# Gate stage of the fused cross-attention kernel: x-parts saved to SBUF and seeded into PSUM by ScalarE, with step order, final transpose banks and engine schedules rearranged

A Trainium2 kernel in raw Bass, reviewed for correctness before it was run.

## The reference

~~~python
import numpy as np
import jax
import jax.numpy as jnp
def _softmax(x, axis=-1):
    return jax.nn.softmax(x, axis=axis)
def _gelu(x):
    return jax.nn.gelu(x, approximate=True)
def _silu(x):
    return jax.nn.silu(x)
def _sigmoid(x):
    return jax.nn.sigmoid(x)
def _layernorm(x, axis=-1, eps=1e-05):
    m = jnp.mean(x, axis=axis, keepdims=True)
    v = jnp.var(x, axis=axis, keepdims=True)
    return (x - m) / jnp.sqrt(v + eps)
def _scatter_add(tgt, idx, src, axis=0):
    return tgt.at[idx].add(src)
def _segment_sum(src, seg, n):
    return jax.ops.segment_sum(src, seg, n)
kernel_name = 'mk_xattn_seq_d1_seqx_r2_aae670'
def setup_inputs(seed: int=0):
    np.random.seed(seed)
    _w = jnp.asarray
    def _rec_inputs():
        import jax
        import jax.numpy as jnp
        _rk = jax.random.key(seed)
        x = -0.000125 + 0.9999 * jax.random.normal(jax.random.fold_in(_rk, 1), (8, 100, 1024), jnp.float32)
        _lenS = 100 - jax.random.randint(jax.random.fold_in(_rk, 7), (8,), 0, max(1, 100 // 4) + 1, jnp.int32)
        _lenS2 = 722 - jax.random.randint(jax.random.fold_in(_rk, 8), (8,), 0, max(1, 722 // 4) + 1, jnp.int32)
        _ctx_1024P = jax.random.normal(jax.random.fold_in(_rk, 11), (8, 16, 512), jnp.float32)
        _ctx_1024c = jax.random.dirichlet(jax.random.fold_in(_rk, 511), 0.3 * jnp.ones((16,), jnp.float32), (8, 722))
        _ctx_1024t = jnp.einsum('bsk,bkd->bsd', _ctx_1024c, _ctx_1024P)
        _ctx_1024t = _ctx_1024t * jax.lax.rsqrt(jnp.mean(jnp.square(_ctx_1024t)) + 1e-12) * 0.953939
        ctx_1024 = 4.13588e-05 + 0.999923 * (_ctx_1024t + 0.3 * jax.random.normal(jax.random.fold_in(_rk, 611), (8, 722, 512), jnp.float32))
        return (x, ctx_1024)
    x, ctx_1024 = _rec_inputs()
    def _L0_xattn_setup():
        import jax, jax.numpy as jnp
        import numpy as np
        EPS = 1e-06
        def _rmsnorm(x, w):
            var = jnp.mean(jnp.square(x), axis=-1, keepdims=True)
            return x * jax.lax.rsqrt(var + EPS) * w
        key = jax.random.key(seed)
        ks = jax.random.split(key, 6)
        B, N, M = (4, 2048, 1024)
        d_model, memory_dim = (1024, 512)
        hidden_states = jax.random.normal(ks[0], (B, N, d_model), dtype=jnp.float32)
        memory = jax.random.normal(ks[1], (B, M, memory_dim), dtype=jnp.float32)
        W_mem = jax.random.normal(ks[2], (d_model, memory_dim), dtype=jnp.float32) / np.sqrt(memory_dim)
        W_gate = jax.random.normal(ks[3], (d_model, 2 * d_model), dtype=jnp.float32) / np.sqrt(2 * d_model)
        b_gate = jax.random.normal(ks[4], (d_model,), dtype=jnp.float32) * 0.01
        norm_w = jnp.ones((d_model,), dtype=jnp.float32)
        return {'hidden_states': hidden_states, 'memory': memory, 'W_mem': W_mem, 'W_gate': W_gate, 'b_gate': b_gate, 'norm_w': norm_w}
    _L0_xattn_all = _L0_xattn_setup()
    _L0_xattn_in = {k: v for k, v in _L0_xattn_all.items() if k in ('W_mem', 'W_gate', 'b_gate', 'norm_w')}
    del _L0_xattn_all
    return {'x': x, 'ctx_1024': ctx_1024, 'L0_xattn_W_mem': _L0_xattn_in['W_mem'], 'L0_xattn_W_gate': _L0_xattn_in['W_gate'], 'L0_xattn_b_gate': _L0_xattn_in['b_gate'], 'L0_xattn_norm_w': _L0_xattn_in['norm_w']}
def reference(x, ctx_1024, L0_xattn_W_mem, L0_xattn_W_gate, L0_xattn_b_gate, L0_xattn_norm_w):
    import jax
    import jax.numpy as jnp
    def _L0_xattn_ref(hidden_states, memory, W_mem, W_gate, b_gate, norm_w):
        import jax, jax.numpy as jnp
        import numpy as np
        EPS = 1e-06
        def _rmsnorm(x, w):
            var = jnp.mean(jnp.square(x), axis=-1, keepdims=True)
            return x * jax.lax.rsqrt(var + EPS) * w
        D = hidden_states.shape[-1]
        memory_proj = jnp.einsum('bme,de->bmd', memory, W_mem)
        scores = jnp.einsum('bnd,bmd->bnm', hidden_states, memory_proj) / jnp.sqrt(jnp.float32(D))
        attn = jax.nn.softmax(scores, axis=-1)
        memory_context = jnp.einsum('bnm,bmd->bnd', attn, memory_proj)
        gate_input = jnp.concatenate([hidden_states, memory_context], axis=-1)
        gate = jax.nn.sigmoid(jnp.einsum('bnf,df->bnd', gate_input, W_gate) + b_gate)
        fused = hidden_states + gate * memory_context
        return _rmsnorm(fused, norm_w)
    x = _L0_xattn_ref(x, ctx_1024, L0_xattn_W_mem, L0_xattn_W_gate, L0_xattn_b_gate, L0_xattn_norm_w)
    return x
_drawn_inputs = setup_inputs
def setup_inputs(seed=0):
    import zlib
    import numpy as np
    out = dict(_drawn_inputs(seed))
    spreads = {'L0_xattn_norm_w': (1.0, 0.2)}
    factors = {'L0_xattn_b_gate': 50.344}
    for name, (base, spread) in spreads.items():
        noise = np.random.default_rng([zlib.crc32(name.encode()), seed]).standard_normal(out[name].shape)
        drawn = base * np.exp(spread * noise) if base else spread * noise
        out[name] = jnp.asarray(drawn.astype(out[name].dtype))
    for name, factor in factors.items():
        out[name] = (out[name] * factor).astype(out[name].dtype)
    return out
~~~

## The kernel before

This version passed the check below.

Parts that the change does not touch are left out, as marked.

~~~python
from contextlib import ExitStack
import concourse.bass as bass
from concourse import mybir
B, N, D = 8, 100, 1024
M, C = 722, 512
P = 128
R = B * N
H = R // 2
KD, KC = D // P, C // P
MT = M // P
ML = M - MT * P
MH = M // 2
BANK = 512
WB = KD * P
EPS = 1e-6
WARM_UP = 27
FIRST, CHUNK = 512, 96
ROWS2 = (R - FIRST) // CHUNK
J_MEM = 0
J_GX = J_MEM + KD // 2
J_MC = J_GX + KD
J_G2 = J_MC + KD // 2
STEPS = [(0, 0, FIRST), (0, FIRST, R)] + [(t, 0, FIRST) for t in range(1, KD)] \
    + [(t, FIRST, R) for t in range(1, KD)]
LAST = len(STEPS) - 1
END0 = STEPS.index((KD - 1, 0, FIRST))
W_HOME = (2, 6, 0, 3, 4, 5, 1, 2)
SPLIT_AT = {n: n + 2 for n in range(KD - 2)}
def build(nc, xT, ctxT, ctxN, w_mem, w_gate_x, w_mem_t, w_gate_mc, b_gate, norm_w, outT, out_rows):
    F32, F32R = mybir.dt.float32, mybir.dt.float32r
    ALU, ACT, AX = mybir.AluOpType, mybir.ActivationFunctionType, mybir.AxisListType
    top = ExitStack()
    with top:
        def sb(scope, name, shape, dt=F32):
            return scope.enter_context(nc.sbuf_tensor(name, shape, dt))
        def sem(name):
            return top.enter_context(nc.semaphore(name))
# ... lines 38 to 80 left out
        q_flat = [a.rearrange("p k r -> p (k r)") for a in (q_hi, q_lo)]
        for i in range(3):
            w_hi.append(q_flat[0][:, i * WB:(i + 1) * WB])
            w_lo.append(q_flat[1][:, i * WB:(i + 1) * WB])
        w_hi.append(sb(top, "w_hi3", [P, WB], F32R))
        w_lo.append(sb(top, "w_lo3", [P, WB], F32R))
        row_out = x_again.rearrange("p k r -> p (k r)")[0:CHUNK, 0:ROWS2 * D]
        ps = top.enter_context(nc.psum_tensor("ps", [P, 8 * BANK], F32))
        def bank(i, cols, rows=P, at=0):
            return ps[0:rows, i * BANK + at:i * BANK + at + cols]
        scores = ps[0:N, 0:2 * (BANK + 1)].rearrange("p (h m) -> p h m", h=2)[:, :, 0:MH]
        GXB, PTB, PTB5, PCB = 2, 4, 5, 6
        G2B, RIB, GLB = 4, 3, 7
        def late_mean(i, n=1):
            return bank(6, n, CHUNK, 8 + i)
        def gate_bank(n):
            r0, r1 = STEPS[n][1:]
            return bank(G2B + n % 2, r1 - r0) if n < LAST else bank(GLB, r1 - r0, P, r0 - FIRST)
        x_in = [sem(f"x_in{k}") for k in range(KD)]
        x_second_in, second_hi_done, second_lo_done = sem("x_second_in"), sem("second_hi_done"), sem("second_lo_done")
        x_first_in, w_first_in = sem("x_first_in"), [sem(f"w_first_in{i}") for i in range(2)]
        w_in = [sem(f"w_in{s}") for s in range(2)]
        ct_in = [sem(f"ct_in{s}") for s in range(2)]
        cn_in = [sem(f"cn_in{s}") for s in range(2)]
        const_in = sem("const_in")
        xa_in = sem("xa_in")
        stored = sem("stored")
        x_hi_done, x_lo_done = sem("x_hi_done"), sem("x_lo_done")
        w_hi_done, w_lo_done = sem("w_hi_done"), sem("w_lo_done")
        first_hi_done, first_lo_done = sem("first_hi_done"), sem("first_lo_done")
# ... lines 111 to 122 left out
        mc_made = sem("mc_made")
        gate_made = sem("gate_made")
        mean_made = sem("mean_made")
        consts_set, idle_work_set = sem("consts_set"), sem("idle_work_set")
        ident_zeroed = sem("ident_zeroed")
        qb_copied = sem("qb_copied")
        top_found, neg_top_set = sem("top_found"), sem("neg_top_set")
        exp_done = sem("exp_done")
        inv_set = sem("inv_set")
        pc_scaled = sem("pc_scaled")
        gx_saved = sem("gx_saved")
        mc_saved = sem("mc_saved")
        gate_summed = sem("gate_summed")
        gate_done = sem("gate_done")
        gated, fused = sem("gated"), sem("fused")
        squared, weighted = sem("squared"), sem("weighted")
        summed = sem("summed")
        mean_copied = sem("mean_copied")
        rooted, late_rooted = sem("rooted"), sem("late_rooted")
        diag_done = sem("diag_done")
        inv_made = sem("inv_made")
        mean_w_set = sem("mean_w_set")
        late_mean_made = sem("late_mean_made")
        late_squared = sem("late_squared")
        turned = sem("turned")
# ... lines 148 to 155 left out
        def _(sp):
            def load_x(k):
                sp.dma_start(acc[:, k, :], xT[k * P:(k + 1) * P, :]).then_inc(x_in[k], 16)
            def load_w(j, src, slot):
                if not isinstance(j, int) or j >= 2:
                    sp.wait_ge(w_lo_done, j - 1)
                sp.dma_start(w_stage[:, slot, :], src).then_inc(w_in[slot], 16)
            def load_ctxT(b, first=False):
                for s in range(2):
                    if not first:
                        sp.wait_ge(ct_lo_done, 2 * b - 1 + s)
                    sp.dma_start(ct_stage[:, 2 * s:2 * s + 2, :],
                                 ct_rows[bass.ds(b * C + s * 2 * P, 2 * P), :]
                                 .rearrange("(k p) m -> p k m", p=P)).then_inc(ct_in[s], 16)
            def load_ctx(b, first=False):
                if not first:
                    sp.wait_ge(cn_lo_done, 2 * b - 1)
# ... lines 173 to 178 left out
                sp.dma_start(cn_stage[0:ML, MT, :],
                             cn_rows[bass.ds(b * M + MT * P, ML), :]).then_inc(cn_in[1], 16)
            sp.dma_start(acc[:, 0, 0:H], xT[0:P, 0:H]).then_inc(x_first_in, 16)
            for i in range(2):
                cols = slice(i * C // 2, (i + 1) * C // 2)
                sp.dma_start(w_stage[:, 0, cols], w_mem[0][:, cols]).then_inc(w_first_in[i], 16)
            sp.dma_start(acc[:, 0, H:R], xT[0:P, H:R]).then_inc(x_in[0], 16)
            sp.dma_start(w_stage[:, 0, C:WB], w_mem[0][:, C:WB]).then_inc(w_in[0], 16)
            sp.dma_start(acc[:, 1, 0:H], xT[P:2 * P, 0:H]).then_inc(x_second_in, 16)
            sp.dma_start(acc[:, 1, H:R], xT[P:2 * P, H:R]).then_inc(x_in[1], 16)
            load_x(2)
            load_w(1, w_mem[1], 1)
# ... lines 191 to 202 left out
            load_w(J_GX + 1, w_gate_x[1], 1)
            def ahead(b, slot):
                load_w(J_GX + 2 + b, wgx_rows[bass.ds((b + 2) * P, P), :], slot)
                load_ctxT(b + 1)
# ... lines 207 to 222 left out
            for k in range(0, KD, 2):
                sp.wait_ge(out_done, k + 2)
                sp.dma_start(out_v[:, k:k + 2, :], acc[:, k:k + 2, 0:FIRST]).then_inc(stored, 16)
            for i in range(ROWS2):
                sp.wait_ge(row_left, i + 1)
                sp.wait_ge(row_right, i + 1)
                sp.dma_start(out_rows[i * CHUNK:(i + 1) * CHUNK, :],
                             row_out[:, i * D:(i + 1) * D]).then_inc(stored, 16)
            sp.wait_ge(stored, 16 * (KD // 2 + ROWS2))
        @block.tensor
        def _(pe):
            def three(outs, weight, stream, first, last, onto=False):
                (wh, wl), done = weight, None
                for wgt, part in ((wh, 0), (wh, 1), (wl, 0)):
# ... lines 237 to 240 left out
                return done
            def w_tile(slot, i):
                return w_hi[slot][:, i * P:(i + 1) * P], w_lo[slot][:, i * P:(i + 1) * P]
            def halves(hi, lo, k):
                return [(hi[:, k, h * H:(h + 1) * H], lo[:, k, h * H:(h + 1) * H]) for h in range(2)]
            pe.wait_ge(idle_work_set, 1)
            for _ in range(WARM_UP):
                nc.tensor.matmul(bank(7, P), idle_work[:, :], idle_work[:, :], start=True, stop=True)
            for k in range(KD):
# ... lines 250 to 279 left out
                if not last_k:
                    for c in range(KC):
                        done = three([bank(c, H), bank(c + 4, H)], w_tile(k // 2 % 2, k % 2 * 4 + c),
                                     halves(act_hi, act_lo, k), False, False)
                else:
                    for h in range(2):
                        for c in range(KC):
                            done = three([bank(c + 4 * h, H)], w_tile(k // 2 % 2, k % 2 * 4 + c),
                                         halves(act_hi, act_lo, k)[h:h + 1], False, True)
                            if (h, c) != (1, KC - 1):
                                done.then_inc(q_made, 1)
                if k % 2 == 1:
                    done.then_inc(w_used, 1)
            def gate_x(slot, k0, k1, keep):
                for k in range(k0, k1):
                    if keep:
                        outs = [bank(GXB, FIRST), bank(GLB, R - FIRST)]
                        stream = [(act_hi[:, k, r0:r1], act_lo[:, k, r0:r1]) for r0, r1 in ((0, FIRST), (FIRST, R))]
                    else:
                        outs, stream = [bank(GXB, H), bank(GXB + 1, H)], halves(act_hi, act_lo, k)
                    last = three(outs, w_tile(slot, k), stream, k == 0, k == KD - 1)
                return last
            def step(b, slot, cuts, keep=False):
                def fill(i):
                    if cuts[i] < cuts[i + 1]:
                        last = gate_x(slot, cuts[i], cuts[i + 1], keep)
                        if cuts[i + 1] == KD:
                            last.then_inc(w_used, 1)
                if cuts[1] > 0:
                    pe.wait_ge(w_lo_done, J_GX + 1 + b)
                    fill(0)
                pe.wait_ge(ct_lo_done, 2 * b + 2)
                pe.wait_ge(qb_copied, 2 * b + 2)
                for h in range(2):
                    at = h * (MH - 1)
                    for k in range(KC):
                        for lhs, rhs, part in ((qb_hi, ct_hi, 0), (qb_hi, ct_lo, 1), (qb_lo, ct_hi, 2)):
                            done = nc.tensor.matmul(bank(h, MH + 1, N), lhs[:, k, :],
                                                    rhs[:, k, at:at + MH + 1],
# ... lines 319 to 321 left out
                if cuts[1] == 0:
                    pe.wait_ge(w_lo_done, J_GX + 1 + b)
                    pe.wait_ge(gx_saved, 2 * b)
                fill(1)
                pe.wait_ge(exp_done, b + 1)
# ... lines 327 to 340 left out
                done.then_inc(pc_made, 1)
                fill(3)
                pe.wait_ge(pc_scaled, b + 1)
                for c in range(KC):
                    done = nc.tensor.transpose(bank(PTB5, N, P, c * N), pc[:, c * P:(c + 1) * P],
                                               ident[0:N, 0:N])
                done.then_inc(pcT_made, 1)
            pe.wait_ge(consts_set, 1)
            pe.wait_ge(q_lo_done, KC)
            step(0, 0, (0, 2, 5, 7, KD))
            CUTS = (0, 0, 4, 7, KD)
            step(1, 1, CUTS)
            with pe.Fori(1, B // 2 - 1) as i:
                step(2 * i, 0, CUTS)
                step(2 * i + 1, 1, CUTS)
            step(B - 2, 0, CUTS)
            step(B - 1, 1, CUTS, keep=True)
            def mc_block(q, slot, free, first_tile=0):
                pe.wait_ge(w_lo_done, J_MC + 1 + q)
                for u in range(first_tile, 2):
                    if free:
                        pe.wait_ge(mc_saved, 2 * q + u - 1)
                    for k in range(KC):
                        done = three([bank(2 * u, H), bank(2 * u + 1, H)], w_tile(slot, u * KC + k),
                                     halves(q_hi, q_lo, k), k == 0, k == KC - 1)
                    done.then_inc(mc_made, 1)
            pe.wait_ge(w_lo_done, J_MC + 1)
            for h in range(2):
                pe.wait_ge(at_lo_done, B // 2 if h == 0 else B)
                for k in range(KC):
                    done = three([bank(h, H)], w_tile(0, k), [halves(q_hi, q_lo, k)[h]], k == 0, k == KC - 1)
            done.then_inc(mc_made, 1)
            pe.wait_ge(gx_saved, 2 * B - 1)
            mc_block(0, 0, False, first_tile=1)
            mc_block(1, 1, True)
            mc_block(2, 0, True)
            mc_block(3, 1, True)
            def gate_mc(n, after=None, work=None):
                t, r0, r1 = STEPS[n]
                pe.wait_ge(w_lo_done, J_G2 + 1 + t)
                if 2 <= n < LAST:
                    pe.wait_ge(gate_summed, n - 1)
                for k in range(KD):
                    if n == 0:
                        pe.wait_ge(mc_lo_done, k + 1)
                    done = three([gate_bank(n)], w_tile(W_HOME[t], k), [(act_hi[:, k, r0:r1], act_lo[:, k, r0:r1])],
                                 k == 0 and n < LAST, k == KD - 1, onto=n == LAST)
                    if k == after:
                        work()
                done.then_inc(gate_made, 1)
            def mean_first():
                pe.wait_ge(summed, END0 + 1)
                for i in range(FIRST // P):
                    done = nc.tensor.matmul(bank(6, 1, P, i), square_sum[:, i * P:(i + 1) * P], mean_w[:, :],
                                            start=True, stop=True)
                done.then_inc(mean_made, 1)
            def inverse():
                pe.wait_ge(diag_done, FIRST // P)
                for i in range(FIRST // P):
                    done = nc.tensor.matmul(bank(RIB, P, P, i * P), ones[:, :], rms_diag[:, i, :],
                                            start=True, stop=True)
                done.then_inc(inv_made, 1)
            def late_sums(i):
                at = FIRST + i * CHUNK
                return square_sum[:, at:at + CHUNK]
            def turn(i, t0, t1):
                at = FIRST + i * CHUNK
                for t in range(t0, t1):
                    done = nc.tensor.transpose(bank(2 * i + t // 4, P, CHUNK, t % 4 * P), acc[:, t, at:at + CHUNK],
                                               ident[:, :])
                return done
            for n in range(END0 + 2):
                gate_mc(n)
            gate_mc(END0 + 2, 4, mean_first)
            gate_mc(END0 + 3, 4, inverse)
            for n in range(END0 + 4, LAST + 1):
                gate_mc(n)
            pe.wait_ge(weighted, LAST)
            turn(0, 0, KD - 1)
            pe.wait_ge(out_done, KD)
            turn(1, 0, KD - 1)
            turn(2, 0, KD - 1)
            pe.wait_ge(summed, LAST)
            pe.wait_ge(late_squared, 1)
            for i in range(ROWS2):
                nc.tensor.matmul(late_mean(i), late_sums(i), mean_w[:, :], start=True, stop=False)
                done = nc.tensor.matmul(late_mean(i), square[:, LAST % 2, i * CHUNK:(i + 1) * CHUNK], mean_w[:, :],
                                        start=False, stop=True)
            done.then_inc(late_mean_made, 1)
            pe.wait_ge(weighted, LAST + 1)
            for i in range(ROWS2):
                turn(i, KD - 1, KD).then_inc(turned, 1)
        @block.scalar
        def _(act):
            def split_w(j, slot, free=None, home=None):
                act.wait_ge(w_in[slot], 8 * (j - slot) + 16)
                if free is not None:
                    act.wait_ge(*free)
                elif not isinstance(j, int) or j >= 2:
                    act.wait_ge(w_used, j - 1)
                home = slot if home is None else home
                nc.scalar.activation(w_hi[home][:, :], w_stage[:, slot, :], ACT.Copy).then_inc(w_hi_done, 1)
            def split_x(k):
                act.wait_ge(x_in[k], 16)
                nc.scalar.activation(act_hi[:, k, :], acc[:, k, :], ACT.Copy).then_inc(x_hi_done, 1)
            def split_ctxT(b):
                if not isinstance(b, int) or b > 0:
                    act.wait_ge(scores_made, 2 * b)
                for s in range(2):
                    act.wait_ge(ct_in[s], 16 * b + 16)
                    nc.scalar.activation(ct_hi[:, 2 * s:2 * s + 2, :], ct_stage[:, 2 * s:2 * s + 2, :],
                                         ACT.Copy).then_inc(ct_hi_done, 1)
            def split_ctx(b, part):
                if part == 0:
                    if not isinstance(b, int) or b > 0:
                        act.wait_ge(pc_made, b)
                    act.wait_ge(cn_in[0], 16 * b + 16)
                    nc.scalar.activation(cn_hi[:, 0:3, :], cn_stage[:, 0:3, :], ACT.Copy).then_inc(cn_hi_done, 1)
                else:
                    act.wait_ge(cn_in[1], 32 * b + 32)
                    nc.scalar.activation(cn_hi[:, 3:MT, :], cn_stage[:, 3:MT, :], ACT.Copy)
                    nc.scalar.activation(cn_hi[0:ML, MT, :], cn_stage[0:ML, MT, :],
                                         ACT.Copy).then_inc(cn_hi_done, 1)
            act.wait_ge(x_first_in, 16)
            nc.scalar.activation(act_hi[:, 0, 0:H], acc[:, 0, 0:H], ACT.Copy).then_inc(first_hi_done, 1)
            for i in range(2):
                cols = slice(i * C // 2, (i + 1) * C // 2)
                act.wait_ge(w_first_in[i], 16)
                nc.scalar.activation(w_hi[0][:, cols], w_stage[:, 0, cols], ACT.Copy).then_inc(first_hi_done, 1)
            act.wait_ge(x_in[0], 16)
            nc.scalar.activation(act_hi[:, 0, H:R], acc[:, 0, H:R], ACT.Copy).then_inc(x_hi_done, 1)
            act.wait_ge(w_in[0], 16)
            nc.scalar.activation(w_hi[0][:, C:WB], w_stage[:, 0, C:WB], ACT.Copy).then_inc(w_hi_done, 1)
            act.wait_ge(x_second_in, 16)
            nc.scalar.activation(act_hi[:, 1, 0:H], acc[:, 1, 0:H], ACT.Copy).then_inc(second_hi_done, 1)
            act.wait_ge(x_in[1], 16)
            nc.scalar.activation(act_hi[:, 1, H:R], acc[:, 1, H:R], ACT.Copy).then_inc(x_hi_done, 1)
            split_x(2)
            split_w(1, 1)
# ... lines 480 to 490 left out
            def copy_q(b):
                nc.scalar.activation(qb_hi[:, :, :], q_hi[:, :, bass.ds(b * N, N)].bitcast(F32),
                                     ACT.Copy).then_inc(qb_copied, 1)
            for h in range(2):
                for c in range(KC):
# ... lines 496 to 499 left out
                    nc.scalar.activation(q_hi[:, c, h * H:(h + 1) * H], bank(c + 4 * h, H),
                                         ACT.Copy).then_inc(q_hi_done, 1)
                if h == 0:
                    act.wait_ge(q_hi_done, KC)
                    copy_q(0)
            act.wait_ge(q_hi_done, 2 * KC)
            def save_gate(b):
                nc.scalar.activation(acc[:, bass.ds(b, 1), 0:H].rearrange("p k r -> p (k r)"), bank(GXB, H),
                                     ACT.Copy).then_inc(gx_saved, 1)
            def step(b, slot, more):
                act.wait_ge(neg_top_set, b + 1)
# ... lines 511 to 519 left out
                nc.scalar.activation(pt_hi[:, 0:MT, :], bank(PTB, MT * N).rearrange("p (t n) -> p t n", n=N),
                                     ACT.Copy)
                nc.scalar.activation(pt_hi[0:ML, MT, :], bank(PTB5, N, ML, KC * N), ACT.Copy).then_inc(pt_hi_done, 1)
                if more:
                    split_ctxT(b + 1)
                act.wait_ge(pc_made, b + 1)
                act.wait_ge(inv_set, b + 1)
                nc.scalar.activation(pc[:, :], bank(PCB, C, N), ACT.Copy,
                                     scale=row_inv[:, :]).then_inc(pc_scaled, 1)
                act.wait_ge(pcT_made, b + 1)
                if more:
                    save_gate(b)
                nc.scalar.activation(q_hi[:, :, bass.ds(b * N, N)],
                                     bank(PTB5, KC * N).rearrange("p (c n) -> p c n", n=N),
                                     ACT.Copy).then_inc(at_hi_done, 1)
                if not more:
                    act.wait_ge(w_used, J_GX + 1 + b)
                    nc.scalar.activation(acc[:, b, 0:FIRST], bank(GXB, FIRST), ACT.Copy).then_inc(gx_saved, 1)
                if more:
                    split_ctx(b + 1, 0)
            step(0, 0, True)
            step(1, 1, True)
            with act.Fori(1, B // 2 - 1) as i:
                step(2 * i, 0, True)
                step(2 * i + 1, 1, True)
            step(B - 2, 0, True)
            step(B - 1, 1, False)
            split_w(J_MC + 1, 1)
            act.wait_ge(const_in, 32)
            nc.scalar.activation(table_probe[:, :], bias_t[:, 0:1], ACT.Sigmoid)
            def mc_tile(k, u):
# ... lines 551 to 554 left out
                nc.scalar.activation(mc[:, bass.ds(k, 1), :].rearrange("p k (h r) -> p (k h) r", h=2), src,
                                     ACT.Copy).then_inc(mc_saved, 1)
            def split_gate_w(t):
                if t < 2:
# ... lines 559 to 562 left out
                    free = (gate_made, 2)
                split_w(J_G2 + t, t % 2, free, W_HOME[t])
            for q in range(KD // 2):
                mc_tile(2 * q, 0)
                mc_tile(2 * q + 1, 1)
                if q < 2:
                    split_w(J_MC + 2 + q, q, (mc_made, 2 * q + 2))
                else:
                    split_gate_w(q - 2)
            def sigmoid(n):
                t, r0, r1 = STEPS[n]
                part = gate[:, n % 2, 0:r1 - r0]
                if n < LAST:
                    act.wait_ge(gate_summed, n + 1)
                else:
                    act.wait_ge(gate_made, n + 1)
                nc.scalar.activation(part, part if n < LAST else gate_bank(n), ACT.Sigmoid,
                                     bias=bias_t[:, t:t + 1]).then_inc(gate_done, 1)
            def weigh(n):
                t, r0, r1 = STEPS[n]
                nc.scalar.activation(acc[:, t, r0:r1], acc[:, t, r0:r1], ACT.Copy,
                                     scale=norm_t[:, t:t + 1]).then_inc(weighted, 1)
            def finish(n):
                t, r0, r1 = STEPS[n]
                act.wait_ge(fused, n + 1)
                if n >= 2:
                    act.wait_ge(summed, n - 1)
                nc.scalar.activation(square[:, n % 2, 0:r1 - r0], acc[:, t, r0:r1], ACT.Square).then_inc(squared, 1)
                act.wait_ge(squared, n + 1)
                weigh(n)
            for n in range(LAST + 1):
                if n in SPLIT_AT:
                    split_gate_w(SPLIT_AT[n])
                if n == END0 + 1 or n == LAST:
                    finish(n - 1)
                    sigmoid(n)
                else:
                    sigmoid(n)
                    if n > 0:
                        finish(n - 1)
            act.wait_ge(late_squared, 1)
            weigh(LAST)
            for i in range(ROWS2):
                act.wait_ge(late_rooted, 1)
                act.wait_ge(turned, i + 1)
                nc.scalar.activation(row_out[:, i * D:i * D + BANK], bank(2 * i, BANK, CHUNK), ACT.Copy,
                                     scale=rms_late[:, i:i + 1]).then_inc(row_left, 1)
        @block.vector
        def _(dve):
            def minus(out, whole, hi):
                return nc.vector.tensor_tensor(out, whole, hi.bitcast(F32), ALU.subtract)
            def split_w(j, slot, home=None):
                dve.wait_ge(w_hi_done, j + 1)
                home = slot if home is None else home
                minus(w_lo[home][:, :], w_stage[:, slot, :], w_hi[home][:, :]).then_inc(w_lo_done, 1)
            def split_x(k):
                dve.wait_ge(x_hi_done, k + 1)
                minus(act_lo[:, k, :], acc[:, k, :], act_hi[:, k, :]).then_inc(x_lo_done, 1)
            def split_ctxT(b):
                for s in range(2):
                    dve.wait_ge(ct_hi_done, 2 * b + s + 1)
                    minus(ct_lo[:, 2 * s:2 * s + 2, :], ct_stage[:, 2 * s:2 * s + 2, :],
                          ct_hi[:, 2 * s:2 * s + 2, :]).then_inc(ct_lo_done, 1)
            def split_ctx(b, part):
                dve.wait_ge(cn_hi_done, 2 * b + part + 1)
                if part == 0:
                    minus(cn_lo[:, 0:3, :], cn_stage[:, 0:3, :], cn_hi[:, 0:3, :]).then_inc(cn_lo_done, 1)
                else:
                    minus(cn_lo[:, 3:MT, :], cn_stage[:, 3:MT, :], cn_hi[:, 3:MT, :])
                    minus(cn_lo[0:ML, MT, :], cn_stage[0:ML, MT, :], cn_hi[0:ML, MT, :]).then_inc(cn_lo_done, 1)
            nc.vector.memset(idle_work[:, :], 0.0).then_inc(idle_work_set, 1)
            dve.wait_ge(first_hi_done, 1)
            minus(act_lo[:, 0, 0:H], acc[:, 0, 0:H], act_hi[:, 0, 0:H]).then_inc(first_lo_done, 1)
            for i in range(2):
                cols = slice(i * C // 2, (i + 1) * C // 2)
                dve.wait_ge(first_hi_done, i + 2)
                minus(w_lo[0][:, cols], w_stage[:, 0, cols], w_hi[0][:, cols]).then_inc(first_lo_done, 1)
            dve.wait_ge(x_hi_done, 1)
            minus(act_lo[:, 0, H:R], acc[:, 0, H:R], act_hi[:, 0, H:R]).then_inc(x_lo_done, 1)
            dve.wait_ge(w_hi_done, 1)
            minus(w_lo[0][:, C:WB], w_stage[:, 0, C:WB], w_hi[0][:, C:WB]).then_inc(w_lo_done, 1)
            dve.wait_ge(second_hi_done, 1)
            minus(act_lo[:, 1, 0:H], acc[:, 1, 0:H], act_hi[:, 1, 0:H]).then_inc(second_lo_done, 1)
            dve.wait_ge(x_hi_done, 2)
            minus(act_lo[:, 1, H:R], acc[:, 1, H:R], act_hi[:, 1, H:R]).then_inc(x_lo_done, 1)
            split_x(2)
            split_w(1, 1)
# ... lines 650 to 660 left out
            def copy_q(b):
                nc.vector.tensor_copy(qb_lo[:, :, :], q_lo[:, :, bass.ds(b * N, N)]).then_inc(qb_copied, 1)
            for h in range(2):
                for c in range(KC):
# ... lines 665 to 670 left out
            dve.wait_ge(q_lo_done, 2 * KC)
            def save_gate(b):
                dve.wait_ge(w_used, J_GX + 1 + b)
                nc.vector.tensor_copy(acc[:, bass.ds(b, 1), H:R].rearrange("p k r -> p (k r)"),
                                      bank(GXB + 1, H)).then_inc(gx_saved, 1)
            def step(b, slot, more):
                for h in range(2):
                    dve.wait_ge(scores_made, 2 * b + h + 1)
                    nc.vector.reduce_max(top_score[:, h:h + 1], bank(h, MH + 1, N), AX.X).then_inc(top_found, 1)
                dve.wait_ge(top_found, 2 * b + 2)
                nc.vector.tensor_scalar(neg_top[:, :], top_score[:, 0:1], top_score[:, 1:2],
# ... lines 682 to 685 left out
                dve.wait_ge(exp_done, b + 1)
                nc.vector.reciprocal(row_inv[:, :], row_sum[:, :]).then_inc(inv_set, 1)
                dve.wait_ge(pt_hi_done, b + 1)
                minus(pt_lo[:, 0:MT, :], bank(PTB, MT * N).rearrange("p (t n) -> p t n", n=N), pt_hi[:, 0:MT, :])
# ... lines 690 to 709 left out
            dve.wait_ge(mc_made, 1)
            nc.vector.memset(mean_w[:, :], 1.0 / D).then_inc(mean_w_set, 1)
            nc.vector.memset(ones[:, :], 1.0).then_inc(mean_w_set, 1)
            nc.vector.memset(minus_half[:, :], -0.5).then_inc(mean_w_set, 1)
            nc.vector.memset(square_sum[:, :], 0.0).then_inc(mean_w_set, 1)
            def mc_tile(k, u):
                dve.wait_ge(mc_saved, k + 1)
# ... lines 717 to 728 left out
            dve.wait_ge(xa_in, 16)
            def sum_squares(n):
                rows = square_sum[:, slice(*STEPS[n][1:])]
                dve.wait_ge(squared, n + 1)
                if n > 0:
                    dve.wait_ge(summed, n)
                nc.vector.tensor_tensor(rows, rows, square[:, n % 2, 0:rows.shape[1]], ALU.add).then_inc(summed, 1)
            def gate_sum(n):
                t, r0, r1 = STEPS[n]
                dve.wait_ge(gate_made, n + 1)
                nc.vector.tensor_tensor(gate[:, n % 2, 0:r1 - r0], gate_bank(n), acc[:, t, r0:r1],
                                        ALU.add).then_inc(gate_summed, 1)
            def gate_times(n):
                t, r0, r1 = STEPS[n]
                part = gate[:, n % 2, 0:r1 - r0]
                dve.wait_ge(gate_done, n + 1)
                nc.vector.tensor_tensor(part, part, mc[:, t, r0:r1], ALU.mult).then_inc(gated, 1)
            def fuse(n):
                t, r0, r1 = STEPS[n]
                dve.wait_ge(gated, n + 1)
                nc.vector.tensor_tensor(acc[:, t, r0:r1], gate[:, n % 2, 0:r1 - r0], x_again[:, t, r0:r1],
                                        ALU.add).then_inc(fused, 1)
            def diagonals():
                dve.wait_ge(rooted, 1)
                for i in range(FIRST // P):
                    nc.vector.tensor_scalar(rms_diag[:, i, :], ident[:, :], rms[:, i:i + 1], None,
                                            ALU.mult).then_inc(diag_done, 1)
            def output(k):
                rows = acc[:, k, 0:FIRST]
                nc.vector.tensor_tensor(rows, rows, bank(RIB, FIRST), ALU.mult).then_inc(out_done, 1)
            for n in range(END0 + 1):
                gate_sum(n)
                if n in SPLIT_AT:
                    split_gate_w(SPLIT_AT[n])
                gate_times(n)
                if n > 0:
                    sum_squares(n - 1)
                fuse(n)
            sum_squares(END0)
            gate_sum(END0 + 1)
            gate_times(END0 + 1)
            fuse(END0 + 1)
            dve.wait_ge(mean_made, 1)
            nc.vector.tensor_scalar(rms[:, :], bank(6, FIRST // P), EPS, None, ALU.add).then_inc(mean_copied, 1)
            diagonals()
            gate_sum(END0 + 2)
            sum_squares(END0 + 1)
            gate_times(END0 + 2)
            fuse(END0 + 2)
            done = 0
            for n in range(END0 + 3, LAST):
                gate_sum(n)
                sum_squares(n - 1)
                gate_times(n)
                fuse(n)
                if n == END0 + 3:
                    dve.wait_ge(weighted, END0 + 1)
                    dve.wait_ge(inv_made, 1)
                while done < min(KD, 2 * (n - END0 - 2)):
                    output(done)
                    done += 1
            sum_squares(LAST - 1)
            gate_times(LAST)
            fuse(LAST)
            part = acc[:, KD - 1, FIRST:R]
            dve.wait_ge(fused, LAST + 1)
            nc.vector.tensor_tensor(square[:, LAST % 2, 0:R - FIRST], part, part, ALU.mult).then_inc(late_squared, 1)
            dve.wait_ge(late_mean_made, 1)
            nc.vector.tensor_scalar(rms_late[:, :], late_mean(0, ROWS2), EPS, None, ALU.add).then_inc(mean_copied, 1)
            for i in range(ROWS2):
                dve.wait_ge(late_rooted, 1)
                dve.wait_ge(turned, i + 1)
                nc.vector.tensor_scalar(row_out[:, i * D + BANK:(i + 1) * D], bank(2 * i + 1, BANK, CHUNK),
                                        rms_late[:, i:i + 1], None, ALU.mult).then_inc(row_right, 1)
        @block.gpsimd
        def _(pool):
            nc.gpsimd.memset(ident[:, :], 0.0).then_inc(ident_zeroed, 1)
            pool.wait_ge(ident_zeroed, 1)
            nc.gpsimd.affine_select(out=ident[:, :], in_=ident[:, :], compare_op=ALU.not_equal, fill=1.0,
                                    base=0, pattern=[[-1, P]], channel_multiplier=1).then_inc(consts_set, 1)
            pool.wait_ge(mean_w_set, 4)
            pool.wait_ge(mean_copied, 1)
            nc.gpsimd.tensor_tensor(rms[:, :], rms[:, :], minus_half[:, :], ALU.pow).then_inc(rooted, 1)
            pool.wait_ge(mean_copied, 2)
            nc.gpsimd.tensor_tensor(rms_late[:, :], rms_late[:, :], minus_half[0:CHUNK, 0:ROWS2],
                                    ALU.pow).then_inc(late_rooted, 1)
def kernel(x, ctx_1024, L0_xattn_W_mem, L0_xattn_W_gate, L0_xattn_b_gate, L0_xattn_norm_w):
# ... lines 816 to 833 left out
    args = [nc.dram_tensor(k, v.shape, mybir.dt.from_np(v.dtype), kind="ExternalInput").ap()
            for k, v in arrays.items()]
    out = nc.dram_tensor("outT", (D, FIRST), mybir.dt.float32, kind="ExternalOutput").ap()
    out_rows = nc.dram_tensor("out_rows", (R - FIRST, D), mybir.dt.float32, kind="ExternalOutput").ap()
# ... lines 838 to 841 left out
~~~

## The change

The gate pre-activation is x·Wx plus mc·Wmc. The change keeps the x-part of all eight column tiles in `acc`, lets ScalarE copy it into the gate's PSUM bank ahead of time, and has TensorE accumulate the second product onto it, so the sigmoid reads PSUM directly and VectorE loses most of its `gate_sum` adds. The first two steps become full 512-column steps, so that both gate banks have been written in full before anything is accumulated onto a seed. Bank 7 no longer holds a kept gate, so the last batch joins the PE loop and the final transposes use bank 7 in place of bank 5.

~~~diff
--- before.py
+++ after.py
@@ -15,13 +15,14 @@
 EPS = 1e-6
 WARM_UP = 27
 FIRST, CHUNK = 512, 96
 ROWS2 = (R - FIRST) // CHUNK
+TURN = ((0, 1), (2, 7), (4, 3))
 J_MEM = 0
 J_GX = J_MEM + KD // 2
 J_MC = J_GX + KD
 J_G2 = J_MC + KD // 2
-STEPS = [(0, 0, FIRST), (0, FIRST, R)] + [(t, 0, FIRST) for t in range(1, KD)] \
+STEPS = [(0, 0, FIRST), (1, 0, FIRST), (0, FIRST, R)] + [(t, 0, FIRST) for t in range(2, KD)] \
     + [(t, FIRST, R) for t in range(1, KD)]
 LAST = len(STEPS) - 1
 END0 = STEPS.index((KD - 1, 0, FIRST))
 W_HOME = (2, 6, 0, 3, 4, 5, 1, 2)
@@ -89,14 +90,14 @@
         def bank(i, cols, rows=P, at=0):
             return ps[0:rows, i * BANK + at:i * BANK + at + cols]
         scores = ps[0:N, 0:2 * (BANK + 1)].rearrange("p (h m) -> p h m", h=2)[:, :, 0:MH]
         GXB, PTB, PTB5, PCB = 2, 4, 5, 6
-        G2B, RIB, GLB = 4, 3, 7
+        G2B, RIB = 4, 3
         def late_mean(i, n=1):
             return bank(6, n, CHUNK, 8 + i)
         def gate_bank(n):
             r0, r1 = STEPS[n][1:]
-            return bank(G2B + n % 2, r1 - r0) if n < LAST else bank(GLB, r1 - r0, P, r0 - FIRST)
+            return bank(G2B + n % 2, r1 - r0)
         x_in = [sem(f"x_in{k}") for k in range(KD)]
         x_second_in, second_hi_done, second_lo_done = sem("x_second_in"), sem("second_hi_done"), sem("second_lo_done")
         x_first_in, w_first_in = sem("x_first_in"), [sem(f"w_first_in{i}") for i in range(2)]
         w_in = [sem(f"w_in{s}") for s in range(2)]
@@ -131,9 +132,9 @@
         inv_set = sem("inv_set")
         pc_scaled = sem("pc_scaled")
         gx_saved = sem("gx_saved")
         mc_saved = sem("mc_saved")
-        gate_summed = sem("gate_summed")
+        gate_summed, seeded = sem("gate_summed"), sem("seeded")
         gate_done = sem("gate_done")
         gated, fused = sem("gated"), sem("fused")
         squared, weighted = sem("squared"), sem("weighted")
         summed = sem("summed")
@@ -289,21 +290,17 @@
                             if (h, c) != (1, KC - 1):
                                 done.then_inc(q_made, 1)
                 if k % 2 == 1:
                     done.then_inc(w_used, 1)
-            def gate_x(slot, k0, k1, keep):
+            def gate_x(slot, k0, k1):
                 for k in range(k0, k1):
-                    if keep:
-                        outs = [bank(GXB, FIRST), bank(GLB, R - FIRST)]
-                        stream = [(act_hi[:, k, r0:r1], act_lo[:, k, r0:r1]) for r0, r1 in ((0, FIRST), (FIRST, R))]
-                    else:
-                        outs, stream = [bank(GXB, H), bank(GXB + 1, H)], halves(act_hi, act_lo, k)
-                    last = three(outs, w_tile(slot, k), stream, k == 0, k == KD - 1)
+                    last = three([bank(GXB, H), bank(GXB + 1, H)], w_tile(slot, k),
+                                 halves(act_hi, act_lo, k), k == 0, k == KD - 1)
                 return last
-            def step(b, slot, cuts, keep=False):
+            def step(b, slot, cuts):
                 def fill(i):
                     if cuts[i] < cuts[i + 1]:
-                        last = gate_x(slot, cuts[i], cuts[i + 1], keep)
+                        last = gate_x(slot, cuts[i], cuts[i + 1])
                         if cuts[i + 1] == KD:
                             last.then_inc(w_used, 1)
                 if cuts[1] > 0:
                     pe.wait_ge(w_lo_done, J_GX + 1 + b)
@@ -349,13 +346,11 @@
             pe.wait_ge(q_lo_done, KC)
             step(0, 0, (0, 2, 5, 7, KD))
             CUTS = (0, 0, 4, 7, KD)
             step(1, 1, CUTS)
-            with pe.Fori(1, B // 2 - 1) as i:
+            with pe.Fori(1, B // 2) as i:
                 step(2 * i, 0, CUTS)
                 step(2 * i + 1, 1, CUTS)
-            step(B - 2, 0, CUTS)
-            step(B - 1, 1, CUTS, keep=True)
             def mc_block(q, slot, free, first_tile=0):
                 pe.wait_ge(w_lo_done, J_MC + 1 + q)
                 for u in range(first_tile, 2):
                     if free:
@@ -369,23 +364,23 @@
                 pe.wait_ge(at_lo_done, B // 2 if h == 0 else B)
                 for k in range(KC):
                     done = three([bank(h, H)], w_tile(0, k), [halves(q_hi, q_lo, k)[h]], k == 0, k == KC - 1)
             done.then_inc(mc_made, 1)
-            pe.wait_ge(gx_saved, 2 * B - 1)
+            pe.wait_ge(gx_saved, 2 * B)
             mc_block(0, 0, False, first_tile=1)
             mc_block(1, 1, True)
             mc_block(2, 0, True)
             mc_block(3, 1, True)
             def gate_mc(n, after=None, work=None):
                 t, r0, r1 = STEPS[n]
                 pe.wait_ge(w_lo_done, J_G2 + 1 + t)
-                if 2 <= n < LAST:
-                    pe.wait_ge(gate_summed, n - 1)
+                if n >= 2:
+                    pe.wait_ge(seeded, n - 1)
                 for k in range(KD):
                     if n == 0:
                         pe.wait_ge(mc_lo_done, k + 1)
                     done = three([gate_bank(n)], w_tile(W_HOME[t], k), [(act_hi[:, k, r0:r1], act_lo[:, k, r0:r1])],
-                                 k == 0 and n < LAST, k == KD - 1, onto=n == LAST)
+                                 k == 0 and n < 2, k == KD - 1, onto=n >= 2)
                     if k == after:
                         work()
                 done.then_inc(gate_made, 1)
             def mean_first():
@@ -405,9 +400,9 @@
                 return square_sum[:, at:at + CHUNK]
             def turn(i, t0, t1):
                 at = FIRST + i * CHUNK
                 for t in range(t0, t1):
-                    done = nc.tensor.transpose(bank(2 * i + t // 4, P, CHUNK, t % 4 * P), acc[:, t, at:at + CHUNK],
+                    done = nc.tensor.transpose(bank(TURN[i][t // 4], P, CHUNK, t % 4 * P), acc[:, t, at:at + CHUNK],
                                                ident[:, :])
                 return done
             for n in range(END0 + 2):
                 gate_mc(n)
@@ -416,10 +411,10 @@
             for n in range(END0 + 4, LAST + 1):
                 gate_mc(n)
             pe.wait_ge(weighted, LAST)
             turn(0, 0, KD - 1)
+            turn(1, 0, KD - 1)
             pe.wait_ge(out_done, KD)
-            turn(1, 0, KD - 1)
             turn(2, 0, KD - 1)
             pe.wait_ge(summed, LAST)
             pe.wait_ge(late_squared, 1)
             for i in range(ROWS2):
@@ -533,9 +528,9 @@
                                      bank(PTB5, KC * N).rearrange("p (c n) -> p c n", n=N),
                                      ACT.Copy).then_inc(at_hi_done, 1)
                 if not more:
                     act.wait_ge(w_used, J_GX + 1 + b)
-                    nc.scalar.activation(acc[:, b, 0:FIRST], bank(GXB, FIRST), ACT.Copy).then_inc(gx_saved, 1)
+                    save_gate(b)
                 if more:
                     split_ctx(b + 1, 0)
             step(0, 0, True)
             step(1, 1, True)
@@ -571,14 +566,20 @@
                     split_gate_w(q - 2)
             def sigmoid(n):
                 t, r0, r1 = STEPS[n]
                 part = gate[:, n % 2, 0:r1 - r0]
-                if n < LAST:
+                if n < 2:
                     act.wait_ge(gate_summed, n + 1)
                 else:
+                    act.wait_ge(gated, n - 1)
+                    act.wait_ge(fused, n - 1)
                     act.wait_ge(gate_made, n + 1)
-                nc.scalar.activation(part, part if n < LAST else gate_bank(n), ACT.Sigmoid,
+                nc.scalar.activation(part, part if n < 2 else gate_bank(n), ACT.Sigmoid,
                                      bias=bias_t[:, t:t + 1]).then_inc(gate_done, 1)
+            def seed(n):
+                t, r0, r1 = STEPS[n]
+                act.wait_ge(gate_done, n - 1)
+                nc.scalar.activation(gate_bank(n), acc[:, t, r0:r1], ACT.Copy).then_inc(seeded, 1)
             def weigh(n):
                 t, r0, r1 = STEPS[n]
                 nc.scalar.activation(acc[:, t, r0:r1], acc[:, t, r0:r1], ACT.Copy,
                                      scale=norm_t[:, t:t + 1]).then_inc(weighted, 1)
@@ -589,24 +590,25 @@
                     act.wait_ge(summed, n - 1)
                 nc.scalar.activation(square[:, n % 2, 0:r1 - r0], acc[:, t, r0:r1], ACT.Square).then_inc(squared, 1)
                 act.wait_ge(squared, n + 1)
                 weigh(n)
+            act.wait_ge(gx_saved, 2 * B)
             for n in range(LAST + 1):
                 if n in SPLIT_AT:
                     split_gate_w(SPLIT_AT[n])
                 if n == END0 + 1 or n == LAST:
                     finish(n - 1)
-                    sigmoid(n)
-                else:
-                    sigmoid(n)
-                    if n > 0:
-                        finish(n - 1)
+                sigmoid(n)
+                if n + 2 <= LAST:
+                    seed(n + 2)
+                if n > 0 and n not in (END0 + 1, LAST):
+                    finish(n - 1)
             act.wait_ge(late_squared, 1)
             weigh(LAST)
             for i in range(ROWS2):
                 act.wait_ge(late_rooted, 1)
                 act.wait_ge(turned, i + 1)
-                nc.scalar.activation(row_out[:, i * D:i * D + BANK], bank(2 * i, BANK, CHUNK), ACT.Copy,
+                nc.scalar.activation(row_out[:, i * D:i * D + BANK], bank(TURN[i][0], BANK, CHUNK), ACT.Copy,
                                      scale=rms_late[:, i:i + 1]).then_inc(row_left, 1)
         @block.vector
         def _(dve):
             def minus(out, whole, hi):
@@ -756,32 +758,27 @@
             def output(k):
                 rows = acc[:, k, 0:FIRST]
                 nc.vector.tensor_tensor(rows, rows, bank(RIB, FIRST), ALU.mult).then_inc(out_done, 1)
             for n in range(END0 + 1):
-                gate_sum(n)
+                if n < 2:
+                    gate_sum(n)
                 if n in SPLIT_AT:
                     split_gate_w(SPLIT_AT[n])
                 gate_times(n)
+                fuse(n)
                 if n > 0:
                     sum_squares(n - 1)
-                fuse(n)
             sum_squares(END0)
-            gate_sum(END0 + 1)
             gate_times(END0 + 1)
             fuse(END0 + 1)
             dve.wait_ge(mean_made, 1)
             nc.vector.tensor_scalar(rms[:, :], bank(6, FIRST // P), EPS, None, ALU.add).then_inc(mean_copied, 1)
             diagonals()
-            gate_sum(END0 + 2)
-            sum_squares(END0 + 1)
-            gate_times(END0 + 2)
-            fuse(END0 + 2)
             done = 0
-            for n in range(END0 + 3, LAST):
-                gate_sum(n)
-                sum_squares(n - 1)
+            for n in range(END0 + 2, LAST):
                 gate_times(n)
                 fuse(n)
+                sum_squares(n - 1)
                 if n == END0 + 3:
                     dve.wait_ge(weighted, END0 + 1)
                     dve.wait_ge(inv_made, 1)
                 while done < min(KD, 2 * (n - END0 - 2)):
@@ -797,9 +794,9 @@
             nc.vector.tensor_scalar(rms_late[:, :], late_mean(0, ROWS2), EPS, None, ALU.add).then_inc(mean_copied, 1)
             for i in range(ROWS2):
                 dve.wait_ge(late_rooted, 1)
                 dve.wait_ge(turned, i + 1)
-                nc.vector.tensor_scalar(row_out[:, i * D + BANK:(i + 1) * D], bank(2 * i + 1, BANK, CHUNK),
+                nc.vector.tensor_scalar(row_out[:, i * D + BANK:(i + 1) * D], bank(TURN[i][1], BANK, CHUNK),
                                         rms_late[:, i:i + 1], None, ALU.mult).then_inc(row_right, 1)
         @block.gpsimd
         def _(pool):
             nc.gpsimd.memset(ident[:, :], 0.0).then_inc(ident_zeroed, 1)
~~~

## The check

The check is the build for the chip, then a run in the instruction-level simulator with its race detector on. The run must end, and the outputs must be finite and agree with the reference within bounds. The ways it can end:

A. it passes
B. a data race: two accesses to the same memory (SBUF, PSUM or DRAM) that nothing orders, a PSUM bank conflict among them
C. a semaphore race: a wait that different increments can meet, or an increment or clear that is not ordered with a wait and can change what the wait sees
D. deadlock or hang: instructions wait on each other for ever, whether the build finds the cycle, the simulator stops, or the run times out
E. NaN or inf turns up in an output or on the way
F. wrong values: finite, but they differ from the reference by more than the check allows
G. a read of memory that was never written or still holds another tile's data, or an access out of bounds
H. the build refuses the kernel: no space, an operand or instruction that the hardware rules do not allow, or a check of the builder such as low-precision accumulation
I. the chip stops the program with an error

## The review, before the run

**Gate steps (new order).** `STEPS` is (0,F), (1,F), (0,late), (2..7,F), (1..7,late), with LAST = 15 and END0 = 8.
- Steps 0 and 1 write all 512 columns of banks 4 and 5 with a start flag. The written-bits are therefore set before `seed(2)` and `seed(3)`.
- The Trainium skill's page "PSUM — Partial Sum Buffer" says ScalarE writes leave those bits alone and a matmul without the first flag adds where they are set. Seeding is sound.
- `seed(n)` is increment n-1 of `seeded`, and PE waits `seeded >= n-1`. It follows `gate_done >= n-1`, so the earlier sigmoid, or for `seed(2)` and `seed(3)` the `gate_sum` that this sigmoid waited for, has read the bank. Safe.
- `gate[:, n % 2]` is reused only after `gated` and `fused` reach n-1. Safe.
- `seed` reads `acc` before `fuse(n)` overwrites it, through seeded → gate_made → gate_done → gated. Safe.

**Weights.** Home 2 serves t=0 (now steps 0 and 2) and later t=7. The visible guard `(gate_made, 2)` would be one short. However, `split_gate_w(7)` runs at n=5 on ACT, after `sigmoid(4)` waited for `gate_made >= 5`. Safe. Step 1 needs t=1, which is split in the mc loop. Safe.

**ACT/DVE cycle in the gate loop.** `sigmoid(n)` needs `fuse(n-2)`. `sum_squares(n-1)` needs `finish(n-1)`, which follows `sigmoid(n)` and needs `fuse(n-1)` and, from n=3, `sum_squares(n-3)`, which stands before `fuse(n-1)` on DVE. At n=9 and n=15 the finish comes first on ACT, and its needs are already met. Outputs still number eight by n=14. No cycle.

**Transposes.** Banks 0/1, 2/7 and 4/3 are used. Bank 3 is protected by `out_done >= KD`. Bank 4 is protected by `weighted >= LAST`, which follows `sigmoid(14)`. Bank 7 has no gate user left. Safe.

**PE loop.** `Fori(1, B // 2)` gives i = 1..3, batches 2..7, after two peeled steps. Correct.

**`gx_saved`: least trust.** Each `save_gate` call adds one, with ACT saving columns 0:400 and DVE saving 400:800.
- Before, PE waited `2 * B - 1` = 15: two saves for each of batches 0..6, plus ACT's single 512-column copy for batch 7.
- DVE cannot have saved batch 7 in that version. Its copy would write `acc[:, 7, 400:800]` from bank 3, which the kept step did not write. It would also overlap ACT's unordered write to `acc[:, 7, 0:512]`, and it would make the wait for 15 ambiguous. The earlier version passed, so DVE made seven saves.

The change makes ACT call `save_gate(b)` for batch 7 (columns 0:400 only), and PE and ACT both wait for 16. There is no hunk anywhere in DVE's `step` or its calls. The hunk offsets agree: +2 after the ACT hunk and still +2 at the DVE gate loop. DVE's part of the step, including the omitted lines, is therefore unchanged, and it still makes seven saves.

Total increments: ACT 8 + DVE 7 = 15. `pe.wait_ge(gx_saved, 2 * B)` comes right after the first mc tile and is never met.
- PE stops before `mc_block(0, 0, False, first_tile=1)`, so `mc_made` stays at 1.
- ACT and DVE then stall in the mc tiles, and SP stalls on `out_done`.
- If PE got past, `act.wait_ge(gx_saved, 2 * B)` would stop ACT for the same reason.

The missing copy also means columns 400:800 of tile 7's x-part are never saved, but the hang comes first.

The remaining doubt is that the DVE call site lies in omitted lines. The old count of 15 determines it indirectly.

No new shape, dtype or allocation is doubtful for the build; `onto` was already used.

Chances: A 9%, B 4%, C 1%, D 81%, E 1%, F 2%, G 1%, H 1%, I 0%.

Forecast: D

## The result

The version deadlocked.

~~~text
DeadlockException: Deadlock detected!
simulate(): machine quiescent with 20 timeline(s) still parked — deadlock:
  core 0 I-1933: parked on SemWait { wait: SyncWait { sync_type: semaphore, id: 146, ant_name: Some("mc_made"), wait_mode: sem_ge_imm, wait_value: Some(2), wait_reg: None }, receive_overhead_ns: 8 }
  core 0 I-1934: parked on DeviceAcquire { device: Engine { engine: Activation, component: WAIT_STAGE }, role: OTHER, parts: DeviceParts { mask: 65535, mode: 0 } }
  core 0 I-1936: parked on DeviceAcquire { device: Engine { engine: Activation, component: WAIT_STAGE }, role: OTHER, parts: DeviceParts { mask: 65535, mode: 0 } }
  core 0 I-220: parked on SemWait { wait: SyncWait { sync_type: semaphore, id: 126, ant_name: Some("w_lo_done"), wait_mode: sem_ge_imm, wait_value: Some(15), wait_reg: None }, receive_overhead_ns: 0 }
  core 0 I-2456: parked on SemWait { wait: SyncWait { sync_type: semaphore, id: 159, ant_name: Some("mc_saved"), wait_mode: sem_ge_imm, wait_value: Some(2), wait_reg: None }, receive_overhead_ns: 7 }
  core 0 I-2458: parked on DeviceAcquire { device: Engine { engine: DVE, component: WAIT_STAGE }, role: OTHER, parts: DeviceParts { mask: 65535, mode: 0 } }
  core 0 I-2460: parked on DeviceAcquire { device: Engine { engine: DVE, component: WAIT_STAGE }, role: OTHER, parts: DeviceParts { mask: 65535, mode: 0 } }
  core 0 I-2462: parked on DeviceAcquire { device: Engine { engine: DVE, component: WAIT_STAGE }, role: OTHER, parts: DeviceParts { mask: 65535, mode: 0 } }
  core 0 I-2464: parked on DeviceAcquire { device: Engine { engine: DVE, component: WAIT_STAGE }, role: OTHER, parts: DeviceParts { mask: 65535, mode: 0 } }
  core 0 I-2466: parked on DeviceAcquire { device: Engine { engine: DVE, component: WAIT_STAGE }, role: OTHER, parts: DeviceParts { mask: 65535, mode: 0 } }
  core 0 I-2468: parked on DeviceAcquire { device: Engine { engine: DVE, component: WAIT_STAGE }, role: OTHER, parts: DeviceParts { mask: 65535, mode: 0 } }
  core 0 I-2470: parked on DeviceAcquire { device: Engine { engine: DVE, component: WAIT_STAGE }, role: OTHER, parts: DeviceParts { mask: 65535, mode: 0 } }
  core 0 I-2472: parked on DeviceAcquire { device: Engine { engine: DVE, component: WAIT_STAGE }, role: OTHER, parts: DeviceParts { mask: 65535, mode: 0 } }
  core 0 I-2642: parked on SemWait { wait: SyncWait { sync_type: semaphore, id: 168, ant_name: Some("mean_copied"), wait_mode: sem_ge_imm, wait_value: Some(1), wait_reg: None }, receive_overhead_ns: 35 }
  core 0 I-2644: parked on D
~~~

## The repair

A later version passed the same check. Against the failing version:

~~~diff
--- before.py
+++ after.py
@@ -549,34 +549,33 @@
                                      ACT.Copy)
                 nc.scalar.activation(mc[:, bass.ds(k, 1), :].rearrange("p k (h r) -> p (k h) r", h=2), src,
                                      ACT.Copy).then_inc(mc_saved, 1)
             def split_gate_w(t):
                 if t < 2:
                     free = (mc_made, 1)
                 elif t < 7:
                     free = (mc_made, 6 if t == 2 else KD)
                 else:
-                    free = (gate_made, 2)
+                    free = (gate_made, 3)
                 split_w(J_G2 + t, t % 2, free, W_HOME[t])
             for q in range(KD // 2):
                 mc_tile(2 * q, 0)
                 mc_tile(2 * q + 1, 1)
                 if q < 2:
                     split_w(J_MC + 2 + q, q, (mc_made, 2 * q + 2))
                 else:
                     split_gate_w(q - 2)
             def sigmoid(n):
                 t, r0, r1 = STEPS[n]
                 part = gate[:, n % 2, 0:r1 - r0]
                 if n < 2:
                     act.wait_ge(gate_summed, n + 1)
                 else:
-                    act.wait_ge(gated, n - 1)
                     act.wait_ge(fused, n - 1)
                     act.wait_ge(gate_made, n + 1)
                 nc.scalar.activation(part, part if n < 2 else gate_bank(n), ACT.Sigmoid,
                                      bias=bias_t[:, t:t + 1]).then_inc(gate_done, 1)
             def seed(n):
                 t, r0, r1 = STEPS[n]
                 act.wait_ge(gate_done, n - 1)
                 nc.scalar.activation(gate_bank(n), acc[:, t, r0:r1], ACT.Copy).then_inc(seeded, 1)
             def weigh(n):
@@ -693,18 +692,20 @@
                 if not isinstance(b, int) or b > 0:
                     split_ctx(b, 1)
                 if more:
                     split_ctxT(b + 1)
                 if more:
                     save_gate(b)
                 dve.wait_ge(at_hi_done, b + 1)
                 minus(q_lo[:, :, bass.ds(b * N, N)], bank(PTB5, KC * N).rearrange("p (c n) -> p c n", n=N),
                       q_hi[:, :, bass.ds(b * N, N)]).then_inc(at_lo_done, 1)
+                if not more:
+                    save_gate(b)
                 if more:
                     split_ctx(b + 1, 0)
             step(0, 0, True)
             step(1, 1, True)
             with dve.Fori(1, B // 2 - 1) as i:
                 step(2 * i, 0, True)
                 step(2 * i + 1, 1, True)
             step(B - 2, 0, True)
             step(B - 1, 1, False)
~~~

## Which parts matter

Each of these was run through the same check:

- only the part of the repair at lines 558 to 558 (from `free = (gate_made, 2)`) of the failing version: deadlocked, as before
- only the part of the repair at lines 573 to 573 (from `act.wait_ge(gated, n - 1)`) of the failing version: deadlocked, as before
- only the part of the repair at lines 702 to 702 (from `if more:`) of the failing version: passed the check

## Why

**The fault.** `gx_saved` has two contributors, and the change moved only one of them.

- ACT calls `save_gate(b)` under `if more:` for batches 0 to 6. The change makes batch 7's `if not more:` branch call it too, which gives eight increments.
- DVE's `step` is not in the change. The repair's context shows its only call, `if more:` / `save_gate(b)`, which gives seven increments for batches 0 to 6.

The total is 15. The change raised PE's wait from `2 * B - 1` (15) to `pe.wait_ge(gx_saved, 2 * B)` (16). It also added `act.wait_ge(gx_saved, 2 * B)` before ACT's gate loop. Before the change, batch 7 used ACT's single 512-column copy, so 15 was exact.

**How the message arises.**
1. In PE's code order, the first `done.then_inc(mc_made, 1)` stands before the `gx_saved` wait. `mc_block(0, 0, False, first_tile=1)`, which gives the second increment, stands after it. PE stops between them with `mc_made` at 1.
2. ACT finishes tile 0 in `mc_tile(0, 0)`. The list then shows a wait on `mc_made` for 2, which fits `mc_tile(1, 1)`. ACT's new `gx_saved` wait is later in its order and is not reached.
3. DVE is parked on `mc_saved` for 2. That is `dve.wait_ge(mc_saved, k + 1)` with k = 1, so it waits for ACT.
4. The wait on `w_lo_done` for 15 (I-220) fits SP's `sp.wait_ge(w_lo_done, j - 1)` with j = 16, the first gate weight. That needs weight 14 split, and ACT's split of it stands behind `mc_tile(1, 1)`.
5. The wait on `mean_copied` for 1 is GpSimd's. DVE is far from that increment.

PE waits for an increment that no engine's program contains. The other engines wait behind PE.

**The repair.** The added `if not more:` / `save_gate(b)` in DVE's step removes the fault. Run alone, that part passed.

It is reachable. Its own `dve.wait_ge(w_used, J_GX + 1 + b)` is met inside PE's last batch, before PE's `gx_saved` wait. DVE has also already given `at_lo_done`, which PE's first mc tile needs.

It cures the fault and does more than fix a count. It writes columns 400:800 of `acc[:, 7]`, the second half of the x-part, which `seed` later copies into the gate bank. Lowering both waits to 15 instead should end the hang but seed tile 7 from columns that never received that x-part. That would probably give wrong values (not run).

**What had nothing to do with it.**
- `free = (gate_made, 3)` alone still deadlocked, and the DVE part passed without it. `split_gate_w(7)` runs at n = 5, after `sigmoid(4)` has waited for `gate_made` to reach 5.
- Dropping `act.wait_ge(gated, n - 1)` alone still deadlocked. That wait is redundant, because `fuse` itself waits on `gated` before it increments `fused`.

**Not settled.** The printed list breaks off and contains no line for PE. Its place at the `gx_saved` wait follows from the counts and from the part that passed.

## On a chip

By the code, the same hang would occur on a chip: PE's `gx_saved` wait asks for 16 and only 15 increments exist, whatever the timing. The Trainium skill's page "Debugging Trainium Hangs" names an unsatisfiable semaphore wait as a cause of kernel-level hangs; no chip run is shown.

## The review in hindsight

The review was right in letter and cause. The deciding step was to count the increments of `gx_saved` on both engines instead of trusting the tidier `2 * B`. DVE's call site was left out, so the review inferred seven saves from the old wait of 15. It then noted that no hunk touches DVE's `step`, and checked this against the hunk offsets. The repair's context confirms the inference.

One detail is wrong: "SP stalls on `out_done`". The tool shows a wait on `w_lo_done` for 15, which fits SP's `load_w` for weight 16, well before the output stores. The printed guard `sp.wait_ge(w_lo_done, j - 1)`, together with ACT's `split_w(J_MC + 2 + q, q, (mc_made, 2 * q + 2))` standing behind `mc_tile(1, 1)`, would have shown it. This does not affect the forecast.

The review also judged the visible guard `(gate_made, 2)` safe through program order, and found no hazard in the gate loop's waits. The part runs agree: the DVE save alone passed with both other repair lines left out.

## What to carry to other kernels

When a special case for the last trip is folded back into the general form, list every engine that contributed to the general form and check that each one now does so on the last trip. When a wait count is raised, find the line that makes each added increment; a round number such as `2 * B` proves nothing. Here the missing increment also stood for a missing copy of data, so check what the increment announces before choosing to lower the wait.
